# Two-layer heterogeneous graph transformer with typed attention over edges

A Trainium2 kernel in Tile, and a series of changes to it. Each change is traced through the code, then its result is given.

The kernel ranks nodes by type class and degree with one-hot matmuls, builds per-node edge lists, and fills the layer-0 key/value table `tabs[0]`. In the fast arm `edges` walks superblocks of up to four 128-node blocks: GpSimd gathers key/value rows into `kv`, and `weighed` multiplies their value halves by weights, reduces the products into `sums` and the weights into `den`. The query work of the next superblock and the `nodes` work of the previous one are Python generators in `work`, advanced by `tick` and drained by `rush`, so they fix the order in which instructions are traced. `nodes` applies the typed linear layer and the normalization, and in layer 0 it scatters `st` tiles into `tabs[1]`, which the layer-1 gathers read. Tile adds the semaphores and slot waits, and the first layer-1 gather carries a manual dependency on every entry of `puts`.

## The inputs

The reference program's inputs, by name, type and shape:

~~~text
x: float32 [6250, 128]
src: int32 [100000]
dst: int32 [100000]
edge_type_32: int32 [100000]
node_type_16: int32 [6250]
L0_gnn_Wk: float32 [2, 16, 128, 128]
L0_gnn_Wq: float32 [2, 16, 128, 128]
L0_gnn_Wv: float32 [2, 16, 128, 128]
L0_gnn_Wa: float32 [2, 16, 128, 128]
L0_gnn_Watt: float32 [2, 8, 32, 16, 16]
L0_gnn_Wmsg: float32 [2, 8, 32, 16, 16]
L0_gnn_pri: float32 [2, 8, 32]
L0_gnn_skip: float32 [2, 16]
L0_gnn_ln_g: float32 [2, 128]
L0_gnn_ln_b: float32 [2, 128]
L0_gnn_ff_w: float32 [128, 128]
L0_gnn_ff_b: float32 [128]
~~~

## The kernel

This version passes the check below. Parts that the changes do not touch are left out, as marked.

~~~python
from contextlib import ExitStack
import concourse.bass as bass
import concourse.tile as tile
from concourse import mybir
from concourse.bass import ds
from concourse.masks import make_identity
from concourse._compat import with_exitstack
F32 = mybir.dt.float32
BF16 = mybir.dt.bfloat16
I32 = mybir.dt.int32
AF = mybir.ActivationFunctionType
ALU = mybir.AluOpType
AX = mybir.AxisListType
PSUM = bass.MemoryType.PSUM
DRAM = bass.MemoryType.DRAM
P = 128
J = 17
BIG = 1.0e30
LN_EPS = 1e-5
SB = 4
NC = 4
BINS = P // NC
CH = 4
def bins_of_degrees(lam):
    return max(0, int(lam - 3.0 * lam ** 0.5))
# ... lines 26 to 69 left out
):
    nc = tc.nc
    N, D = out.shape
    NP = x.shape[0]
    NT = NP // P
    EC = src.shape[1]
    NCH = EC // J
    L, TY, _, _ = Wk.shape
    _, H, RT, HS, _ = Watt.shape
    HP = H // 2
    TG = RT // 16
    TC = TY // NC
    CB = -(-int(N / NC + 2.5 * (N / NC) ** 0.5) // P)
    NB = NC * CB
    NR = NB * P
    LOW = bins_of_degrees(P * EC / N)
    CT = slots_of_blocks(N / NC, P * EC / N, CB) * NC
    KB = [len(c) for c in CT]
    KO = [sum(KB[:b]) for b in range(NB)]
    KS = sum(KB)
    PAD = P * EC + P
    assert D == P and H * HS == D and H == 8 and HS == 16 and EC % J == 0 and NP > N and L == 2
    assert max(KB) * H + P <= 512 and max(KB) <= P and min(KB) >= CH and NR >= NP and NB <= P and TY == NC * TC
    keep = ctx.enter_context(tc.tile_pool(name="keep", bufs=1))
    wts = ctx.enter_context(tc.tile_pool(name="wts", bufs=1))
    dram = ctx.enter_context(tc.tile_pool(name="dram", bufs=1, space=DRAM))
    tabs = [dram.tile([NP * RT, 2 * D], F32, name=f"tab{l}") for l in range(L)]
    kvs = dram.tile([PAD, 1], I32, name="kvs")
    typed = dram.tile([NB, P], I32, name="typed")
    xrd = dram.tile([NR, D], F32, name="xrd")
    hrd = dram.tile([NR, D], F32, name="hrd")
    qrd = [dram.tile([NR, D], F32, name=f"qrd{l}") for l in range(L)]
    ident = keep.tile([P, P], F32, name="ident")
    make_identity(nc, ident)
    ell = keep.tile([P, KS], I32, name="ell")
    neg = keep.tile([P, KS], F32, name="neg")
    degr = keep.tile([P, NB], F32, name="degr")
    nonempty = keep.tile([P, NB], F32, name="nonempty")
    start = keep.tile([P, NB], I32, name="start")
    node = keep.tile([P, NB], I32, name="node")
    row2 = keep.tile([P, TG, NB], I32, name="row2")
    alpha = keep.tile([P, L, NB], F32, name="alpha")
    beta = keep.tile([P, L, NB], F32, name="beta")
    over = keep.tile([1, 1], I32, name="over")
    deepest = keep.tile([1, 1], I32, name="deepest")
    wkqv = wts.tile([P, 3, TY, D], F32, name="wkqv")
    wq0 = wts.tile([P, TY, D], F32, name="wq0")
    wa = wts.tile([P, TY, D], F32, name="wa")
    bdk = wts.tile([P, RT, 2 * HS], F32, name="bdk")
    bdv = wts.tile([P, RT, 2 * HS], F32, name="bdv")
    prit = wts.tile([P, RT], F32, name="prit")
    gt = wts.tile([P, L, D], F32, name="gt")
    bt = wts.tile([P, L, D], F32, name="bt")
    ffw = wts.tile([P, D], F32, name="ffw")
    ffb = wts.tile([1, D], F32, name="ffb")
    one_row = wts.tile([1, P], F32, name="one_row")
    def load_typed(to, w):
        nc.scalar.dma_start(to, w.rearrange("t d o -> d t o"))
    def load_edge_weights(l):
        nc.vector.memset(bdk, 0.0)
        nc.vector.memset(bdv, 0.0)
        for h in range(H):
            s = slice(h * HS, (h + 1) * HS)
            c = slice((h % 2) * HS, (h % 2 + 1) * HS)
            nc.scalar.dma_start(bdk[s, :, c], Watt[l, h].rearrange("t d o -> d t o"))
            nc.scalar.dma_start(bdv[s, :, c], Wmsg[l, h].rearrange("t d o -> d t o"))
            nc.scalar.dma_start(prit[s, :], pri[l, h:h + 1, :].to_broadcast([HS, RT]))
    def scale_edge_weights():
        nc.vector.tensor_scalar(prit, prit, 1.0 / float(HS) ** 0.5, None, op0=ALU.mult)
        nc.vector.tensor_tensor(bdk, bdk, prit.unsqueeze(2).to_broadcast([P, RT, 2 * HS]),
                                op=ALU.mult)
# ... lines 141 to 152 left out
    def superblocks(n):
        k = -(-n // SB)
        for c in range(k):
            yield n * c // k, n * (c + 1) // k - n * c // k
    def rows(ap, i0, k):
        return ap[i0 * P:(i0 + k) * P, :].rearrange("(i p) d -> p i d", p=P)
    def masked(pool, types, ntb, hT, n):
        for t in types:
            xm = pool.tile([P, SB * P], F32, name="xm", bufs=TC)
            nc.vector.scalar_tensor_tensor(xm[:, :n], ntb[:, :n], float(t), hT[:, :n],
                                           op0=ALU.is_equal, op1=ALU.mult)
            yield t, xm
    def typed_linear(pool, types, ntb, hT, n, outs):
        types = list(types)
        for t, xm in masked(pool, types, ntb, hT, n):
            for ps, w in outs:
                nc.tensor.matmul(ps[:, :n], w[:, t, :], xm[:, :n],
                                 start=(t == types[0]), stop=(t == types[-1]))
    def transposed(nps, src_of, k):
        tr = nps.tile([P, SB * P], F32, name="nb")
        for i in range(k):
            nc.tensor.transpose(tr[:, i * P:(i + 1) * P], src_of(i), ident)
        return tr
    def table_block(pool, ps_pool, kT, vT, i, share, bufs, store):
        for tg in range(TG):
            tt = slice(tg * 16, (tg + 1) * 16)
            st = pool.tile([P, 16, 2 * D], F32, name="st", bufs=bufs)
            for half, (yT, bd) in enumerate(((kT, bdk), (vT, bdv))):
                for hp in range(HP):
                    s = slice(hp * 2 * HS, (hp + 1) * 2 * HS)
                    pt = ps_pool.tile([P, SB * P], F32, name="nb").rearrange(
                        "p (t c) -> p t c", t=16)
                    nc.tensor.matmul(pt, yT[s, i * P:(i + 1) * P], bd[s, tt, :],
                                     start=True, stop=True)
                    c0 = half * D + hp * 2 * HS
                    to = st[:, :, c0:c0 + 2 * HS]
                    if hp in share:
                        nc.vector.tensor_copy(to, pt)
                    else:
                        nc.scalar.copy(to, pt)
                yield
            store(tg, st)
    prep = ctx.enter_context(ExitStack())
    pp = prep.enter_context(tc.tile_pool(name="prep", bufs=1))
    pp2 = prep.enter_context(tc.tile_pool(name="prep2", bufs=2))
    pps = prep.enter_context(tc.tile_pool(name="prep_ps", bufs=1, space=PSUM))
    dsti = pp.tile([P, EC], I32, name="dsti")
    srci = pp.tile([P, EC], I32, name="srci")
    eti = pp.tile([P, EC], I32, name="eti")
    kvi = pp.tile([P, EC], I32, name="kvi")
    nxt = pp.tile([P, 1], I32, name="nxt")
    nti = pp.tile([P, NT], I32, name="nti")
    nc.sync.dma_start(dsti, dst[0:P])
    nc.sync.dma_start(nxt, dst[1:P + 1, 0:1])
    nc.sync.dma_start(srci, src)
    nc.sync.dma_start(eti, etype)
    nc.sync.dma_start(nti, ntype.rearrange("(i p) -> p i", p=P))
    coli = pp.tile([P, P], I32, name="coli")
    nc.gpsimd.iota(coli, pattern=[[1, P]], base=0, channel_multiplier=0)
    rowi = pp.tile([P, 1], I32, name="rowi")
    nc.gpsimd.iota(rowi, pattern=[[0, 1]], base=0, channel_multiplier=1)
    nodef = pp.tile([P, NT], F32, name="nodef")
    nc.gpsimd.iota(nodef, pattern=[[P, NT]], base=0, channel_multiplier=1,
                   allow_small_or_imprecise_dtypes=True)
    colf = pp.tile([P, P], F32, name="colf")
    nc.vector.tensor_copy(colf, coli)
    rowf = pp.tile([P, 1], F32, name="rowf")
    nc.vector.tensor_copy(rowf, rowi)
    ones = pp.tile([P, P], F32, name="ones")
    nc.vector.memset(ones, 1.0)
    colb = pp.tile([P, P], BF16, name="colb")
    nc.vector.tensor_copy(colb, colf)
    below = pp.tile([P, P], F32, name="below")
    nc.vector.tensor_scalar(below, colf, rowf, None, op0=ALU.is_lt)
    above = pp.tile([P, P], F32, name="above")
    nc.vector.tensor_scalar(above, colf, rowf, None, op0=ALU.is_gt)
    nc.vector.scalar_tensor_tensor(kvi, srci, float(RT), eti, op0=ALU.mult, op1=ALU.add)
    falls = pp.tile([P, EC], F32, name="falls", tag="lo")
    nc.vector.tensor_tensor(falls[:, :EC - 1], dsti[:, :EC - 1], dsti[:, 1:], op=ALU.is_gt)
    nc.vector.tensor_tensor(falls[:, EC - 1:], dsti[:, EC - 1:], nxt, op=ALU.is_gt)
    nfalls = pp.tile([P, 1], F32, name="nfalls")
    nc.vector.tensor_reduce(nfalls, falls, axis=AX.X, op=ALU.add)
    nf_ps = pps.tile([1, 1], F32, name="ps")
    nc.tensor.matmul(nf_ps, nfalls, ones[:, 0:1], start=True, stop=True)
    nfi = pp.tile([1, 1], I32, name="nfi")
    nc.vector.tensor_copy(nfi, nf_ps)
    def degrees(got):
        loi = pp.tile([P, EC], I32, name="loi", tag="lo")
        hii = pp.tile([P, EC], I32, name="hii")
        lob = pp.tile([P, EC], BF16, name="lob")
        hib = pp.tile([P, EC], BF16, name="hib")
# ... lines 244 to 247 left out
        deg_ps = pps.tile([P, NT], F32, name="ps")
        for c in range(NCH):
            cols = slice(c * J, (c + 1) * J)
            ol = pp2.tile([P, J, P], BF16, name="ol")
            oh = pp2.tile([P, J, NT], BF16, name="oh")
# ... lines 253 to 257 left out
            for j in range(J):
                nc.tensor.matmul(deg_ps, ol[:, j, :], oh[:, j, :],
                                 start=(c == 0 and j == 0), stop=(c == NCH - 1 and j == J - 1))
            yield
        yield
        deg = pp.tile([P, NT], F32, name="deg")
        nc.vector.tensor_copy(deg, deg_ps)
        tot_ps = pps.tile([P, NT], F32, name="ps")
        nc.tensor.matmul(tot_ps, ones, deg, start=True, stop=True)
        tot = pp.tile([P, NT], F32, name="tot")
        yield
        nc.vector.tensor_copy(tot, tot_ps)
        pre_ps = pps.tile([P, NT], F32, name="ps")
        nc.tensor.matmul(pre_ps, above, deg, start=True, stop=True)
        ptr = pp.tile([P, NT], F32, name="ptr")
# ... lines 273 to 275 left out
        nc.vector.tensor_tensor(ptr, ptr, pre_ps, op=ALU.add)
        got.append((deg, ptr))
        yield
    unsorted = nc.values_load(nfi[0:1, 0:1], min_val=0, max_val=P * EC)
    cnt = dram.tile([NP + P, 1], I32, name="cnt")
    order = dram.tile([P * EC, 2], I32, name="order")
    with tc.If(unsorted > 0):
        found = []
        for _ in degrees(found):
            pass
        ptr = found[0][1]
        ptri = pp.tile([P, NT], I32, name="ptri")
        nc.vector.tensor_copy(ptri, ptr)
        nc.sync.dma_start(cnt[:NP, 0].rearrange("(i p) -> p i", p=P), ptri)
        with tc.For_i(0, EC, 1) as j:
            pair = pp.tile([P, 2], I32, name="pair")
            nc.vector.tensor_copy(pair[:, 0:1], dsti[:, ds(j, 1)])
            nc.vector.tensor_copy(pair[:, 1:2], kvi[:, ds(j, 1)])
            df = pp.tile([P, 1], F32, name="df")
            nc.vector.tensor_copy(df, pair[:, 0:1])
            c0 = pp.tile([P, 1], I32, name="c0")
# ... lines 297 to 299 left out
            dr_ps = pps.tile([P, P], F32, name="ps")
            nc.tensor.transpose(dr_ps, df.to_broadcast([P, P]), ident)
            same = pp.tile([P, P], F32, name="same")
            nc.vector.tensor_scalar(same, dr_ps, df, None, op0=ALU.is_equal)
            prior = pp.tile([P, P], F32, name="prior")
            nc.vector.tensor_tensor(prior, same, below, op=ALU.mult)
            n_same = pp.tile([P, 1], F32, name="n_same")
            nc.vector.tensor_reduce(n_same, same, axis=AX.X, op=ALU.add)
            n_prior = pp.tile([P, 1], F32, name="n_prior")
            nc.vector.tensor_reduce(n_prior, prior, axis=AX.X, op=ALU.add)
            c0f = pp.tile([P, 1], F32, name="c0f")
            nc.vector.tensor_copy(c0f, c0)
            pos = pp.tile([P, 1], I32, name="pos")
            nc.vector.tensor_tensor(pos, n_prior, c0f, op=ALU.add)
            c1 = pp.tile([P, 1], I32, name="c1")
            nc.vector.tensor_tensor(c1, n_same, c0f, op=ALU.add)
            last = pp.tile([P, 1], F32, name="last")
            nc.vector.tensor_scalar(last, n_prior, 1.0, n_same, op0=ALU.add, op1=ALU.is_equal)
            spare = pp.tile([P, 1], F32, name="spare")
# ... lines 319 to 321 left out
            to = pp.tile([P, 1], I32, name="to")
# ... lines 323 to 329 left out
        both = pp.tile([P, EC, 2], I32, name="both")
# ... lines 331 to 334 left out
    zrow = pp.tile([P, 1], I32, name="zrow")
    nc.vector.memset(zrow, 0)
    nc.sync.dma_start(kvs[P * EC:, :], zrow)
    zeros = pp.tile([P, 2 * D], F32, name="zeros")
    nc.vector.memset(zeros, 0.0)
    for r in range(N * RT, NP * RT, P):
        n = min(P, NP * RT - r)
        nc.sync.dma_start(tabs[1][r:r + n, :], zeros[:n])
    with tc.tile_pool(name="tp", bufs=2) as tp, \
            tc.tile_pool(name="tlin", bufs=1, space=PSUM) as tlin, \
            tc.tile_pool(name="tnb", bufs=5, space=PSUM) as tnb:
        def rank_order():
            found = []
            yield from degrees(found)
            deg, ptr = found[0]
            real = pp.tile([P, NT], F32, name="real")
            nc.vector.tensor_scalar(real, nodef, float(N), None, op0=ALU.is_lt)
            nc.vector.tensor_tensor(deg, deg, real, op=ALU.mult)
            clsi = pp.tile([P, NT], I32, name="clsi")
            nc.vector.tensor_single_scalar(clsi, nti, TC.bit_length() - 1,
                                           op=ALU.arith_shift_right)
            key = pp.tile([P, NT], F32, name="key")
            nc.vector.tensor_scalar(key, deg, float(LOW), 0.0, op0=ALU.subtract, op1=ALU.max)
            nc.vector.tensor_scalar(key, key, float(BINS - 1), float(BINS - 1),
                                    op0=ALU.min, op1=ALU.subtract)
            nc.vector.scalar_tensor_tensor(key, clsi, float(BINS), key,
                                           op0=ALU.mult, op1=ALU.subtract)
            none = pp.tile([P, NT], F32, name="none")
            nc.vector.tensor_scalar(none, real, -1.0, -float(NR + P), op0=ALU.add, op1=ALU.mult)
            nc.vector.tensor_tensor(key, key, none, op=ALU.add)
            def keys_of(i0, k):
                oc = pp2.tile([P, SB, P], F32, name="oc")
                nc.vector.tensor_tensor(
                    oc[:, :k], key[:, i0:i0 + k].unsqueeze(2).to_broadcast([P, k, P]),
                    colf.unsqueeze(1).to_broadcast([P, k, P]), op=ALU.is_equal)
                return oc
            hist_ps = pps.tile([P, NT], F32, name="ps")
# ... lines 372 to 378 left out
            hist = pp.tile([P, NT], F32, name="hist")
            nc.vector.tensor_copy(hist, hist_ps)
            tot = pp.tile([P, 1], F32, name="ctot")
            nc.vector.tensor_reduce(tot, hist, axis=AX.X, op=ALU.add)
            same = pp.tile([P, P], F32, name="sameclass")
            sh = BINS.bit_length() - 1
            cc = pp.tile([P, P], I32, name="cc")
            nc.vector.tensor_single_scalar(cc, coli, sh, op=ALU.arith_shift_right)
            rci = pp.tile([P, 1], I32, name="rci")
            nc.vector.tensor_single_scalar(rci, rowi, sh, op=ALU.arith_shift_right)
            rcf = pp.tile([P, 1], F32, name="rcf")
            nc.vector.tensor_copy(rcf, rci)
            nc.vector.tensor_scalar(same, cc, rcf, None, op0=ALU.is_equal)
            first = pp.tile([P, P], F32, name="firstkeys")
            nc.vector.tensor_tensor(first, same, above, op=ALU.mult)
            suf_ps = pps.tile([P, 1], F32, name="ps")
            nc.tensor.matmul(suf_ps, first, tot, start=True, stop=True)
            base = pp.tile([P, NT], F32, name="base")
# ... lines 397 to 399 left out
            suf = pp.tile([P, 1], F32, name="suf")
# ... lines 401 to 403 left out
            cls_ps = pps.tile([P, 1], F32, name="ps")
            nc.tensor.matmul(cls_ps, same, tot, start=True, stop=True)
            yield
            full = pp.tile([P, 1], F32, name="full")
            nc.vector.tensor_scalar(full, cls_ps, float(CB * P), None, op0=ALU.is_gt)
            nf2_ps = pps.tile([P, 1], F32, name="ps")
            nc.tensor.matmul(nf2_ps, ones, full, start=True, stop=True)
            yield
            fits = pp.tile([P, 1], F32, name="fits")
            nc.vector.tensor_scalar(fits, nf2_ps, 0.0, None, op0=ALU.is_le)
            yield
            rank = pp.tile([P, NT], F32, name="rank")
            for i0, k in superblocks(NT):
                oc = keys_of(i0, k)
                c_ps = pps.tile([P, SB, P], F32, name="ps")
# ... lines 419 to 431 left out
            ranki = pp.tile([P, NT], I32, name="ranki")
            nc.vector.tensor_copy(ranki, rank)
            parts = pp.tile([P, 2, NT], I32, name="parts")
            nc.vector.tensor_single_scalar(parts[:, 0], ranki, P - 1, op=ALU.bitwise_and)
            nc.vector.tensor_single_scalar(parts[:, 1], ranki, 7, op=ALU.arith_shift_right)
            partf = pp.tile([P, 2, NT], F32, name="partf")
            nc.vector.tensor_copy(partf, parts)
            say = pp.tile([P, NT, 4], F32, name="say")
            nc.vector.tensor_scalar(say[:, :, 0], nodef, 1.0, None, op0=ALU.add)
            for c, what in enumerate((ptr, deg, nti)):
                nc.vector.tensor_copy(say[:, :, 1 + c], what)
            yield
            say_ps = pps.tile([P, 4, NB], F32, name="ps")
            for i0, k in superblocks(NT):
                sl = slice(i0, i0 + k)
                ol = pp2.tile([P, SB, P], F32, name="rl", bufs=1)
# ... lines 448 to 450 left out
                oh = pp2.tile([P, SB, NB], F32, name="rh", bufs=1)
# ... lines 452 to 454 left out
                ov = pp2.tile([P, SB, 4, NB], F32, name="rv", bufs=1)
# ... lines 456 to 463 left out
            meta = pp.tile([P, 4, NB], F32, name="meta")
# ... lines 465 to 468 left out
            gap = pp.tile([P, NB], F32, name="gap")
# ... lines 470 to 472 left out
            nc.vector.tensor_scalar(node, meta[:, 0], -1.0, None, op0=ALU.add)
            for tg in range(TG):
                nc.vector.tensor_scalar(row2[:, tg], meta[:, 0], float(TG), float(tg - TG),
                                        op0=ALU.mult, op1=ALU.add)
            some = pp.tile([P, NB], I32, name="some")
            nc.vector.tensor_scalar(some, meta[:, 0], -1.0, float(NP - 1),
                                    op0=ALU.add, op1=ALU.min)
            ty_ps = pps.tile([NB, P], F32, name="ps")
            nc.tensor.transpose(ty_ps, meta[:, 3], ident)
            yield
            tyr = pp.tile([NB, P], I32, name="tyr")
# ... lines 484 to 486 left out
            for i0, k in superblocks(NB):
                for b in range(i0, i0 + k):
                    nc.gpsimd.indirect_dma_start(
                        out=ell[:, KO[b]:KO[b] + KB[b]], out_offset=None, in_=kvs[:],
                        in_offset=bass.IndirectOffsetOnAxis(ap=start[:, b:b + 1], axis=0))
                    nc.vector.tensor_scalar(neg[:, KO[b]:KO[b] + KB[b]], colf[:, :KB[b]],
                                            degr[:, b:b + 1], -BIG, op0=ALU.is_ge, op1=ALU.mult)
                yield
                xr = tp.tile([P, SB, D], F32, name="xr")
# ... lines 496 to 501 left out
            onehot = pp.tile([P, NB, TY], F32, name="onehot", tag="both")
# ... lines 503 to 505 left out
            for l in range(L):
                sk = pp2.tile([P, TY], F32, name="sk")
                nc.scalar.dma_start(sk, skip[l:l + 1, :].to_broadcast([P, TY]))
                nc.scalar.activation(sk, sk, AF.Sigmoid)
                oa = pp.tile([P, NB, TY], F32, name="oa", tag="hii")
# ... lines 511 to 517 left out
            room = pp.tile([P, NB], F32, name="room")
# ... lines 519 to 526 left out
            two = pp.tile([P, 2], F32, name="two")
# ... lines 528 to 531 left out
            two_ps = pps.tile([2, P], F32, name="ps")
            nc.tensor.transpose(two_ps, two, ident)
            yield
            most = pp.tile([2, 1], F32, name="most")
            nc.vector.tensor_reduce(most, two_ps, axis=AX.X, op=ALU.max)
            mt_ps = pps.tile([1, 2], F32, name="ps")
# ... lines 538 to 543 left out
        def linears0(got, i0, k):
            n = k * P
            hr = tp.tile([P, SB, D], F32, name="hr")
            nc.sync.dma_start(hr[:, :k], rows(x, i0, k))
            ntb = tp.tile([P, SB * P], I32, name="ntb")
# ... lines 549 to 551 left out
            tr = tlin.tile([P, SB * P], F32, name="l0")
            for i in range(k):
                nc.tensor.transpose(tr[:, i * P:(i + 1) * P], hr[:, i, :], ident)
            hT = tp.tile([P, SB * P], F32, name="hT")
            nc.scalar.copy(hT[:, :n], tr[:, :n])
            ps = [tlin.tile([P, SB * P], F32, name=f"l{i}") for i in range(2)]
            yield
            for t, xm in masked(tp, range(TY), ntb, hT, n):
                for i in range(2):
                    nc.tensor.matmul(ps[i][:, :n], wkqv[:, i, t, :], xm[:, :n],
                                     start=(t == 0), stop=(t == TY - 1))
                yield
            kT, vT = (tp.tile([P, SB * P], F32, name=f"yT{i}") for i in range(2))
            nc.scalar.copy(kT[:, :n], ps[0][:, :n])
            nc.scalar.copy(vT[:, :n], ps[1][:, :n])
            got.append((kT, vT))
            yield
        got = []
        sbs = list(superblocks(NT))
        for _ in linears0(got, *sbs[0]):
            next(ranking, None)
        for s, (i0, k) in enumerate(sbs):
            beside = linears0(got, *sbs[s + 1]) if s + 1 < len(sbs) else iter(())
            for i in range(k):
                def store(tg, st, b=i0 + i):
                    nc.sync.dma_start(
                        tabs[0].rearrange("(n g t) c -> g n (t c)", g=TG, t=16)[
                            tg, b * P:(b + 1) * P, :],
                        st.rearrange("p t c -> p (t c)"))
                for half, _ in enumerate(table_block(tp, tnb, *got[s], i, (1,), 3, store)):
                    next(beside, None)
                    if half % 4 == 3:
                        next(beside, None)
                    next(ranking, None)
            for _ in beside:
                pass
        for _ in ranking:
            pass
    prep.close()
    def arm(fast):
        puts = []
        STB = 3 if fast else 2
        ep = ctx2.enter_context(tc.tile_pool(name="ep", bufs=2))
        npl = ctx2.enter_context(tc.tile_pool(name="npl", bufs=1))
        qwp = ctx2.enter_context(tc.tile_pool(name="qwp", bufs=2, space=PSUM))
        accp = ctx2.enter_context(tc.tile_pool(name="accp", bufs=2, space=PSUM))
        nps = ctx2.enter_context(tc.tile_pool(name="nps", bufs=4, space=PSUM))
        sbs = []
        if fast:
            for c in range(NC):
                for i0, k in superblocks(CB):
                    sbs.append((c * CB + CB - i0 - k, k, range(c * TC, (c + 1) * TC)))
            sbs.sort(key=lambda sb: sb[0])
        else:
            sbs = [(i0, k, range(TY)) for i0, k in superblocks(NB)]
        def types_of(i0, k):
            ntb = npl.tile([P, SB * P], I32, name="ntb", bufs=3)
            nc.sync.dma_start(
                ntb[:, :k * P],
                typed.rearrange("b p -> (b p)")[i0 * P:(i0 + k) * P].unsqueeze(0)
                .to_broadcast([P, k * P]))
            return ntb
        def old_rows(of, i0, k):
            hr = npl.tile([P, SB, D], F32, name="hr", bufs=3)
            nc.sync.dma_start(hr[:, :k], rows(of, i0, k))
            return hr
        def q_rows(ps, k, tag):
            qT = npl.tile([P, SB * P], F32, name="qT")
            nc.scalar.copy(qT[:, :k * P], ps[:, :k * P])
            yield
            tq = transposed(nps, lambda i: qT[:, i * P:(i + 1) * P], k)
            q = ep.tile([P, SB, D], F32, name="q", tag=tag, bufs=2 if tag == "q" else 1)
            nc.scalar.copy(q[:, :k].rearrange("p i d -> p (i d)"), tq[:, :k * P])
            return q
        def queries0(got, i0, k, types):
            ntb, hr = types_of(i0, k), old_rows(xrd, i0, k)
            hT = transposed(nps, lambda i: hr[:, i, :], k)
            yield
            ps = nps.tile([P, SB * P], F32, name="nb")
            typed_linear(npl, types, ntb, hT, k * P, [(ps, wq0)])
            yield
            q = yield from q_rows(ps, k, "q")
            got.append((q, ntb, hr))
        def queries1(got, i0, k, types):
            q = ep.tile([P, SB, D], F32, name="q")
            nc.sync.dma_start(q[:, :k], rows(qrd[1], i0, k))
            got.append((q, types_of(i0, k), old_rows(hrd, i0, k)))
            yield
        def edges(l):
            queries = queries1 if l else queries0
            got, work = [], []
            for _ in queries(got, *sbs[0]):
                pass
            def spread(gen, steps, slots):
                work.append([gen, steps / slots, 0.0])
            def tick(n):
                if work:
                    w = work[0]
                    w[2] += w[1] * n
                    while w[2] >= 1.0:
                        w[2] -= 1.0
                        if next(w[0], work) is work:
                            work.pop(0)
                            break
            def rush(gen=None):
                while work and (gen is None or any(w[0] is gen for w in work)):
                    for _ in work.pop(0)[0]:
                        pass
            def slots(s):
                return sum(KB[b] for b in range(sbs[s][0], sbs[s][0] + sbs[s][1]))
            def query(s, i):
                qw = qwp.tile([P, 512], F32, name="qw")
                nc.scalar.copy(qw[:, :D], got[s][0][:, i, :])
                return qw
            def weighed(s, i, chunks, kvt, w, sums, den):
                nc.vector.tensor_reduce(den[:, i, :], w.rearrange("p k h -> p h k"),
                                        axis=AX.X, op=ALU.add)
                acc = accp.tile([P, CH, D], F32, name="acc")
                for (j0, j1), kv in zip(chunks, kvt):
                    c = j1 - j0
                    v = kv[:, :c, D:]
                    to = v if j0 else acc
                    nc.vector.tensor_tensor(
                        to.rearrange("p k (h d) -> p k h d", h=H),
# ... lines 676 to 680 left out
                nc.vector.tensor_reduce(sums[:, i, :], acc.rearrange("p k c -> p c k"),
                                        axis=AX.X, op=ALU.add)
                i0, k, _ = sbs[s]
                if i == k - 1:
                    hag = normalized(sums, den, i0, k)
                    nxt = min(s + 1, len(sbs) - 1)
                    spread(nodes(l, *sbs[s], hag, *got[s][1:]), (13 + 8 * k) if l == 0 else 12,
                           slots(nxt) - 0.5 * KB[sbs[nxt][0]])
            sums_of = None
            qw = query(0, 0)
            for s, (i0, k, types) in enumerate(sbs):
                asked = None
                if s + 1 < len(sbs):
                    asked = queries(got, *sbs[s + 1])
                    spread(asked, 6, 0.5 * KB[i0])
                sums = ep.tile([P, SB, D], F32, name="sums")
                den = ep.tile([P, SB, H], F32, name="den")
                for i in range(k):
                    b = i0 + i
                    K = KB[b]
                    a = ep.tile([P, max(KB), H], F32, name="a")
                    w = qw[:, D:D + K * H].rearrange("p (k h) -> p k h", h=H)
                    chunks = [(j, min(j + CH, K)) for j in range(0, K, CH)]
                    kvt = []
                    for j0, j1 in chunks:
                        kv = ep.tile([P, CH, 2 * D], F32, name="kv", bufs=12)
                        kvt.append(kv)
                        for j in range(j0, j1):
                            at = KO[b] + j
                            get = nc.gpsimd.indirect_dma_start(
                                out=kv[:, j - j0, :], out_offset=None, in_=tabs[l][:],
                                in_offset=bass.IndirectOffsetOnAxis(ap=ell[:, at:at + 1], axis=0))
                            if l == 1:
                                for put in puts:
                                    tc.add_manual_dep(
                                        get.ins, put.ins.name,
                                        mybir.DependencyInfo(mybir.DependencyClass.Sync,
                                                             mybir.DependencyReason.DATA),
# ... lines 719 to 731 left out
                    if sums_of:
                        for _ in sums_of:
                            pass
                    av = a[:, :K, :]
                    nc.vector.tensor_tensor(
                        av, av, neg[:, KO[b]:KO[b] + K].unsqueeze(2).to_broadcast([P, K, H]),
                        op=ALU.add)
                    m = ep.tile([P, H], F32, name="m")
# ... lines 740 to 745 left out
                    if i + 1 < k:
                        qw = query(s, i + 1)
                    elif asked:
                        rush(asked)
                        qw = query(s + 1, 0)
            for _ in sums_of:
                pass
            rush()
        def normalized(acc, den, i0, k):
            rd = ep.tile([P, SB, H], F32, name="rd")
            nc.vector.reciprocal(rd[:, :k], den[:, :k])
            nc.vector.tensor_tensor(
                rd[:, :k], rd[:, :k],
                nonempty[:, i0:i0 + k].unsqueeze(2).to_broadcast([P, k, H]), op=ALU.mult)
            hag = ep.tile([P, SB, D], F32, name="hag", bufs=1)
            nc.vector.tensor_tensor(
                hag[:, :k].rearrange("p i (h d) -> p (i h) d", h=H),
                acc[:, :k].rearrange("p i (h d) -> p (i h) d", h=H),
                rd[:, :k].rearrange("p i h -> p (i h)").unsqueeze(2).to_broadcast([P, k * H, HS]),
                op=ALU.mult)
            return hag
        def rstd_of(mv, k):
            v = npl.tile([P, SB], F32, name="v")
            nc.vector.tensor_scalar(v[:, :k], mv[:, :k, 1], LN_EPS, None, op0=ALU.add)
            gi = npl.tile([P, SB], I32, name="gi")
            nc.vector.tensor_single_scalar(gi[:, :k], v[:, :k].bitcast(I32), 1,
                                           op=ALU.arith_shift_right)
            ri = npl.tile([P, SB], I32, name="ri")
# ... lines 774 to 777 left out
            t = npl.tile([P, SB], F32, name="t")
# ... lines 779 to 784 left out
        def stats(mv, i, what):
            bn = npl.tile([P, 6], F32, name="bn", bufs=2)
            nc.vector.bn_stats(bn, what)
            nc.vector.bn_aggr(mv[:, i, :], bn)
        def nodes(l, i0, k, types, hag, ntb, hr):
            n = k * P
            last = l == L - 1
            final = fast and i0 + k == NB
            late = []
            def steps(gen):
                for _ in gen:
                    for _ in range(2):
                        for what in late:
                            what[0] -= 1
                        while late and late[0][0] <= 0:
                            late.pop(0)[1]()
                        yield
            hb = npl.tile([P, SB, D], F32, name="hb")
            for i in range(k):
                nc.scalar.activation(hb[:, i, :], hr[:, i, :], AF.Copy,
                                     scale=beta[:, l, i0 + i:i0 + i + 1])
            hT = transposed(nps, lambda i: hag[:, i, :], k)
            yield
            y = nps.tile([P, SB * P], F32, name="nb")
            typed_linear(npl, types, ntb, hT, n, [(y, wa)])
            yield
            th = npl.tile([P, SB * P], F32, name="th")
            nc.scalar.activation(th[:, :n], y[:, :n], AF.Tanh, scale=0.5)
            yield
            nc.vector.scalar_tensor_tensor(th[:, :n], th[:, :n], 1.0, y[:, :n],
                                           op0=ALU.add, op1=ALU.mult)
            t2 = transposed(nps, lambda i: th[:, i * P:(i + 1) * P], k)
            yield
            hs = npl.tile([P, SB, D], F32, name="hs")
            mv = npl.tile([P, SB, 2], F32, name="mv")
# ... lines 820 to 826 left out
            for i in range(k):
                nc.vector.scalar_tensor_tensor(hs[:, i, :], hs[:, i, :], mv[:, i, 0:1], gt[:, l],
                                               op0=ALU.subtract, op1=ALU.mult)
                nc.vector.scalar_tensor_tensor(hs[:, i, :], hs[:, i, :], rs[:, i:i + 1], bt[:, l],
                                               op0=ALU.mult, op1=ALU.add)
            hT = transposed(nps, lambda i: hs[:, i, :], k)
            yield
            if not last:
                if fast and i0 == 0:
                    scale_edge_weights()
                nc.sync.dma_start(rows(hrd, i0, k), hs[:, :k])
                ps = [nps.tile([P, SB * P], F32, name="nb") for _ in range(3)]
                typed_linear(npl, types, ntb, hT, n, [(ps[i], wkqv[:, i]) for i in range(3)])
                yield
                kT, vT = (npl.tile([P, SB * P], F32, name=f"kvT{i}") for i in range(2))
                for to, of in zip((kT, vT), ps):
                    nc.scalar.copy(to[:, :n], of[:, :n])
                q = yield from q_rows(ps[2], k, "qn")
                nc.sync.dma_start(rows(qrd[1], i0, k), q[:, :k])
                yield
                for i in range(k):
                    def scatter(tg, st, b):
                        put = nc.gpsimd.indirect_dma_start(
                            out=tabs[1].rearrange("(n t) c -> n (t c)", t=16),
                            out_offset=bass.IndirectOffsetOnAxis(ap=row2[:, tg, b:b + 1], axis=0),
                            in_=st.rearrange("p t c -> p (t c)"), in_offset=None,
                            bounds_check=NP * TG - 1, oob_is_err=False)
                        if fast:
                            for other in puts:
                                tc.declare_no_dep(put.ins, other.ins, reason="rows of other nodes")
                            puts.append(put)
                    def store(tg, st, b=i0 + i):
                        late.append([3, lambda: scatter(tg, st, b)])
                    yield from steps(table_block(ep, nps, kT, vT, i, (1, 3) if final else (),
                                                 STB, store))
                while late:
                    yield from steps(iter((0,)))
                return
            h2 = npl.tile([P, SB * P], F32, name="h2", tag="th")
            nc.scalar.copy(h2[:, :n], hT[:, :n])
            xr = npl.tile([P, SB, D], F32, name="xr", tag="hb")
            nc.sync.dma_start(xr[:, :k], rows(xrd, i0, k))
            f = nps.tile([P, SB * P], F32, name="nb")
# ... lines 870 to 877 left out
            o = npl.tile([P, SB, D], F32, name="o")
# ... lines 879 to 884 left out
            yield
            for i in range(0 if final else k):
                put_out(o, i0, i)
        def put_out(o, i0, i):
            b = i0 + i
            nc.gpsimd.indirect_dma_start(
                out=out, out_offset=bass.IndirectOffsetOnAxis(ap=node[:, b:b + 1], axis=0),
                in_=o[:, i, :], in_offset=None, bounds_check=N - 1, oob_is_err=False)
        def edges_any(l):
            with tc.tile_pool(name="sp", bufs=1) as sp:
                if l == 0:
                    for i0, k, types in sbs:
                        got = []
                        for _ in queries0(got, i0, k, types):
                            pass
                        nc.sync.dma_start(rows(qrd[0], i0, k), got[0][0][:, :k])
                qa = sp.tile([P, NB, D], F32, name="qa")
                nc.sync.dma_start(qa, qrd[l].rearrange("(b p) d -> p b d", p=P))
                acc = sp.tile([P, NB, D], F32, name="sacc")
                den = sp.tile([P, NB, H], F32, name="sden")
                m = sp.tile([P, NB, H], F32, name="sm")
                left = sp.tile([P, NB], F32, name="left")
                pos = sp.tile([P, NB], I32, name="pos")
# ... lines 908 to 913 left out
                with tc.For_i(0, rounds, 1):
                    for b in range(NB):
                        ki = sp.tile([P, 1], I32, name="ki", bufs=2)
# ... lines 917 to 919 left out
                        kv = sp.tile([P, 2 * D], F32, name="skv", bufs=2)
# ... lines 921 to 923 left out
                        off = sp.tile([P, 1], F32, name="off", bufs=2)
# ... lines 925 to 927 left out
                        e = sp.tile([P, 2, H], F32, name="se", bufs=2)
                        a = sp.tile([P, H], F32, name="sa", bufs=2)
# ... lines 930 to 932 left out
                        mn = sp.tile([P, H], F32, name="smn", bufs=2)
# ... lines 934 to 939 left out
                        nc.vector.tensor_tensor(den[:, b, :], den[:, b, :], e[:, 1], op=ALU.add)
                        for what, w in ((acc[:, b, :], e[:, 0]), (kv[:, D:], e[:, 1])):
                            v = what.rearrange("p (h d) -> p h d", h=H)
                            nc.vector.tensor_tensor(
                                v, v, w.unsqueeze(2).to_broadcast([P, H, HS]), op=ALU.mult)
                        nc.vector.tensor_tensor(acc[:, b, :], acc[:, b, :], kv[:, D:], op=ALU.add)
                    nc.vector.tensor_scalar(left, left, -1.0, None, op0=ALU.add)
                    nc.vector.tensor_scalar(pos, pos, 1.0, float(PAD - 1),
                                            op0=ALU.add, op1=ALU.min)
                nc.vector.tensor_scalar(den, den, 1e-30, None, op0=ALU.max)
                for i0, k, types in sbs:
                    hag = normalized(acc[:, i0:i0 + k], den[:, i0:i0 + k], i0, k)
                    for _ in nodes(l, i0, k, types, hag, types_of(i0, k),
                                   old_rows(hrd if l else xrd, i0, k)):
                        pass
        for l in range(L):
            if l == 0:
# ... lines 957 to 959 left out
                if not fast:
                    scale_edge_weights()
            else:
                load_typed(wa, Wa[1])
            if fast:
                edges(l)
            else:
                edges_any(l)
    full = nc.values_load(over[0:1, 0:1], min_val=0, max_val=1)
# ... lines 969 to 975 left out
_WEIGHTS = ['Wk', 'Wq', 'Wv', 'Wa', 'Watt', 'Wmsg', 'pri', 'skip', 'ln_g', 'ln_b', 'ff_w', 'ff_b']
def _padded(a, shape, fill):
    import numpy as _np
    a = _np.asarray(a)
    out = _np.full(shape, fill, a.dtype)
    out.reshape(-1)[:a.size] = a.reshape(-1)
    return out
def kernel(**inputs):
    import numpy as _np
    import concourse.bacc as _bacc
    from concourse.bass_utils import run_bass_kernel_spmd as _run
    n, d = inputs["x"].shape
    e = inputs["src"].shape[0]
# ... lines 989 to 1001 left out
    for name, a in given.items():
        arrays[f"in_{name}_dram"] = a
        args.append(nc.dram_tensor(f"in_{name}_dram", a.shape, mybir.dt.from_np(a.dtype),
                                   kind="ExternalInput").ap())
    args.append(nc.dram_tensor("out_0_dram", (n, d), F32, kind="ExternalOutput").ap())
# ... lines 1007 to 1011 left out
~~~

## The check

Each version is built for the chip and then run in the instruction-level simulator with its race detector on. The run must end, and the outputs must be finite and agree with the reference within bounds. A version can fail by a data race (a PSUM bank conflict among them), a semaphore race, a deadlock, NaN or inf, wrong values, a read of memory that it has not written, or a refusal by the build. The simulator fills memory that was never written with NaN and refuses most reads of bytes that still belong to an earlier tile. Tile gives a tile its slot at its first write; tiles of one tag take their slots in the order in which the code first writes them, while other ready work may be reordered; a deadlock over slots is found when the kernel is built.

## Change 1, to the kernel above

This one passes the check and is taken as given; some later changes start from it.

~~~diff
--- before.py
+++ after.py
@@ -684,7 +684,7 @@
                 if i == k - 1:
                     hag = normalized(sums, den, i0, k)
                     nxt = min(s + 1, len(sbs) - 1)
-                    spread(nodes(l, *sbs[s], hag, *got[s][1:]), (13 + 8 * k) if l == 0 else 12,
+                    spread(nodes(l, *sbs[s], hag, *got[s][1:]), (12 + 4 * k) if l == 0 else 12,
                            slots(nxt) - 0.5 * KB[sbs[nxt][0]])
             sums_of = None
             qw = query(0, 0)
~~~

## Change 2, on top of change 1

~~~diff
--- before.py
+++ after.py
@@ -615,12 +615,12 @@
             hr = npl.tile([P, SB, D], F32, name="hr", bufs=3)
             nc.sync.dma_start(hr[:, :k], rows(of, i0, k))
             return hr
-        def q_rows(ps, k, tag):
+        def q_rows(ps, k):
             qT = npl.tile([P, SB * P], F32, name="qT")
             nc.scalar.copy(qT[:, :k * P], ps[:, :k * P])
             yield
             tq = transposed(nps, lambda i: qT[:, i * P:(i + 1) * P], k)
-            q = ep.tile([P, SB, D], F32, name="q", tag=tag, bufs=2 if tag == "q" else 1)
+            q = ep.tile([P, SB, D], F32, name="q")
             nc.scalar.copy(q[:, :k].rearrange("p i d -> p (i d)"), tq[:, :k * P])
             return q
         def queries0(got, i0, k, types):
@@ -630,7 +630,7 @@
             ps = nps.tile([P, SB * P], F32, name="nb")
             typed_linear(npl, types, ntb, hT, k * P, [(ps, wq0)])
             yield
-            q = yield from q_rows(ps, k, "q")
+            q = yield from q_rows(ps, k)
             got.append((q, ntb, hr))
         def queries1(got, i0, k, types):
             q = ep.tile([P, SB, D], F32, name="q")
@@ -757,7 +757,7 @@
             nc.vector.tensor_tensor(
                 rd[:, :k], rd[:, :k],
                 nonempty[:, i0:i0 + k].unsqueeze(2).to_broadcast([P, k, H]), op=ALU.mult)
-            hag = ep.tile([P, SB, D], F32, name="hag", bufs=1)
+            hag = ep.tile([P, SB, D], F32, name="hag")
             nc.vector.tensor_tensor(
                 hag[:, :k].rearrange("p i (h d) -> p (i h) d", h=H),
                 acc[:, :k].rearrange("p i (h d) -> p (i h) d", h=H),
@@ -793,12 +793,11 @@
             late = []
             def steps(gen):
                 for _ in gen:
-                    for _ in range(2):
-                        for what in late:
-                            what[0] -= 1
-                        while late and late[0][0] <= 0:
-                            late.pop(0)[1]()
-                        yield
+                    for what in late:
+                        what[0] -= 1
+                    while late and late[0][0] <= 0:
+                        late.pop(0)[1]()
+                    yield
             hb = npl.tile([P, SB, D], F32, name="hb")
             for i in range(k):
                 nc.scalar.activation(hb[:, i, :], hr[:, i, :], AF.Copy,
@@ -841,7 +840,7 @@
                 kT, vT = (npl.tile([P, SB * P], F32, name=f"kvT{i}") for i in range(2))
                 for to, of in zip((kT, vT), ps):
                     nc.scalar.copy(to[:, :n], of[:, :n])
-                q = yield from q_rows(ps[2], k, "qn")
+                q = yield from q_rows(ps[2], k)
                 nc.sync.dma_start(rows(qrd[1], i0, k), q[:, :k])
                 yield
                 for i in range(k):
@@ -856,7 +855,7 @@
                                 tc.declare_no_dep(put.ins, other.ins, reason="rows of other nodes")
                             puts.append(put)
                     def store(tg, st, b=i0 + i):
-                        late.append([3, lambda: scatter(tg, st, b)])
+                        late.append([2, lambda: scatter(tg, st, b)])
                     yield from steps(table_block(ep, nps, kT, vT, i, (1, 3) if final else (),
                                                  STB, store))
                 while late:
~~~

The change puts the `q` tile of `nodes` under the two-slot tag of the queries, gives `hag` two slots, and makes `steps` yield once per table half with a `late` count of 2. Two things are to be checked: whether the `q` tiles of `queries0` and `nodes` can share two slots without a circular wait, and whether each `scatter` is issued before its `st` slot is needed again.

The queries of superblock s+1 enter `work` before `nodes` of s-1, so `tick` finishes them first. Both `q` slots then hold queries: that of s is read by `nc.scalar.copy(qw[:, :D], got[s][0][:, i, :])` up to its last block, that of s+1 later still. `nodes` writes its own `q` after seven printed yields. With 28 steps over 3.5 blocks, for four equal blocks, that is one block after its start, while `query(s, 3)` is untraced until block 2 ends.

This copy into `q` has `tq` ready and stands on ScalarE, which the fast arm's `tc.manual_schedule()` holds to its written order. It needs a third slot of two. The slot is freed by the last `query` of superblock s, a ScalarE copy written behind it, which `tc.manual_schedule()` does not let move ahead. `tq` holds one `nb` and three `pt` tiles the others, their ScalarE copies also behind, so the fourth `pt` matmul waits. The circle is closed.

The `late` count of 2 reaches zero before the second-next `st`, so that place holds.

Verdict: it deadlocks.

Result: the version deadlocked.

~~~text
DeadlockException: Deadlock detected!
Tile q_7682 (needed by I-7683, InstTensorCopy from kernel.py::624) is waiting for a slot of tag 'q' (without tag= or offset=, a tile's tag is its name) of pool 'ep' (bufs=2); all of that tag's slots are held by q_6960, q_7438.
Tile nb_7697 (needed by I-7698, InstMatmult from kernel.py::185) is waiting for a slot of tag 'nb' (without tag= or offset=, a tile's tag is its name) of pool 'nps' (bufs=4); all of that tag's slots are held by nb_7677, nb_7688, nb_7691, nb_7694.
If the tiles on a line above must be live at the same time, raise bufs= for their tag or give some of them another tag.
  line 1006, in kernel: with tile.TileContext(nc) as tc:
~~~

## Change 3, to the kernel above

~~~diff
--- before.py
+++ after.py
@@ -615,12 +615,12 @@
             hr = npl.tile([P, SB, D], F32, name="hr", bufs=3)
             nc.sync.dma_start(hr[:, :k], rows(of, i0, k))
             return hr
-        def q_rows(ps, k, tag):
+        def q_rows(ps, k):
             qT = npl.tile([P, SB * P], F32, name="qT")
             nc.scalar.copy(qT[:, :k * P], ps[:, :k * P])
             yield
             tq = transposed(nps, lambda i: qT[:, i * P:(i + 1) * P], k)
-            q = ep.tile([P, SB, D], F32, name="q", tag=tag, bufs=2 if tag == "q" else 1)
+            q = ep.tile([P, SB, D], F32, name="q")
             nc.scalar.copy(q[:, :k].rearrange("p i d -> p (i d)"), tq[:, :k * P])
             return q
         def queries0(got, i0, k, types):
@@ -630,7 +630,7 @@
             ps = nps.tile([P, SB * P], F32, name="nb")
             typed_linear(npl, types, ntb, hT, k * P, [(ps, wq0)])
             yield
-            q = yield from q_rows(ps, k, "q")
+            q = yield from q_rows(ps, k)
             got.append((q, ntb, hr))
         def queries1(got, i0, k, types):
             q = ep.tile([P, SB, D], F32, name="q")
@@ -645,18 +645,18 @@
             def spread(gen, steps, slots):
                 work.append([gen, steps / slots, 0.0])
             def tick(n):
-                if work:
-                    w = work[0]
+                for w in list(work):
                     w[2] += w[1] * n
-                    while w[2] >= 1.0:
+                    while w[2] >= 1.0 and w in work:
                         w[2] -= 1.0
                         if next(w[0], work) is work:
-                            work.pop(0)
-                            break
-            def rush(gen=None):
-                while work and (gen is None or any(w[0] is gen for w in work)):
-                    for _ in work.pop(0)[0]:
-                        pass
+                            work.remove(w)
+            def rush(gen):
+                for w in list(work):
+                    if gen is None or w[0] is gen:
+                        work.remove(w)
+                        for _ in w[0]:
+                            pass
             def slots(s):
                 return sum(KB[b] for b in range(sbs[s][0], sbs[s][0] + sbs[s][1]))
             def query(s, i):
@@ -750,14 +750,14 @@
                         qw = query(s + 1, 0)
             for _ in sums_of:
                 pass
-            rush()
+            rush(None)
         def normalized(acc, den, i0, k):
             rd = ep.tile([P, SB, H], F32, name="rd")
             nc.vector.reciprocal(rd[:, :k], den[:, :k])
             nc.vector.tensor_tensor(
                 rd[:, :k], rd[:, :k],
                 nonempty[:, i0:i0 + k].unsqueeze(2).to_broadcast([P, k, H]), op=ALU.mult)
-            hag = ep.tile([P, SB, D], F32, name="hag", bufs=1)
+            hag = ep.tile([P, SB, D], F32, name="hag")
             nc.vector.tensor_tensor(
                 hag[:, :k].rearrange("p i (h d) -> p (i h) d", h=H),
                 acc[:, :k].rearrange("p i (h d) -> p (i h) d", h=H),
@@ -793,12 +793,11 @@
             late = []
             def steps(gen):
                 for _ in gen:
-                    for _ in range(2):
-                        for what in late:
-                            what[0] -= 1
-                        while late and late[0][0] <= 0:
-                            late.pop(0)[1]()
-                        yield
+                    for what in late:
+                        what[0] -= 1
+                    while late and late[0][0] <= 0:
+                        late.pop(0)[1]()
+                    yield
             hb = npl.tile([P, SB, D], F32, name="hb")
             for i in range(k):
                 nc.scalar.activation(hb[:, i, :], hr[:, i, :], AF.Copy,
@@ -841,7 +840,7 @@
                 kT, vT = (npl.tile([P, SB * P], F32, name=f"kvT{i}") for i in range(2))
                 for to, of in zip((kT, vT), ps):
                     nc.scalar.copy(to[:, :n], of[:, :n])
-                q = yield from q_rows(ps[2], k, "qn")
+                q = yield from q_rows(ps[2], k)
                 nc.sync.dma_start(rows(qrd[1], i0, k), q[:, :k])
                 yield
                 for i in range(k):
@@ -856,7 +855,7 @@
                                 tc.declare_no_dep(put.ins, other.ins, reason="rows of other nodes")
                             puts.append(put)
                     def store(tg, st, b=i0 + i):
-                        late.append([3, lambda: scatter(tg, st, b)])
+                        late.append([2, lambda: scatter(tg, st, b)])
                     yield from steps(table_block(ep, nps, kT, vT, i, (1, 3) if final else (),
                                                  STB, store))
                 while late:
~~~

The change lets `tick` advance all queued generators, limits `rush` to the named one, merges the `q` tags, doubles `hag` and halves the yields of `steps`. Two things are to be checked: whether interleaved `nodes` and queries can take the `q` and `nb` slots in traced order without a circular wait, and whether one `nodes` is done with its single-slot `npl` tiles before the next writes them.

`spread(asked, 6, 0.5 * KB[i0])` gives the queries 12 steps per block, and `queries0` writes `q` at its fourth `next`, a third of a block in. `nodes` gets 45 steps over about 2.5 blocks, since superblock 1 has three, and writes its `q` after seven printed yields, about half a block after its later start. In superblock 1 the `q` tiles thus come as those of superblocks 1 and 2, then that of `nodes`. `query(1, 2)`, traced at the end of block 1, is still to come.

The two slots hold both queries. The ScalarE copy into the third `q` waits, and the fast arm's `tc.manual_schedule()` holds ScalarE to its written order. `query(1, 2)`, which frees the first slot, is a ScalarE copy written behind it, and `tc.manual_schedule()` does not let it move ahead. `tq` keeps one `nb`, three `pt` tiles keep the rest until their ScalarE copies behind the waiting one run, and the fourth `pt` matmul stops TensorE. Nothing can advance.

Of the single-slot `npl` tiles, `hb` and `th` have one writer here: only the `nodes` of superblock 0 is in `work`.

Verdict: it deadlocks.

Result: the version deadlocked.

~~~text
DeadlockException: Deadlock detected!
Tile q_7665 (needed by I-7666, InstTensorCopy from kernel.py::624) is waiting for a slot of tag 'q' (without tag= or offset=, a tile's tag is its name) of pool 'ep' (bufs=2); all of that tag's slots are held by q_6960, q_7438.
Tile nb_7678 (needed by I-7679, InstMatmult from kernel.py::185) is waiting for a slot of tag 'nb' (without tag= or offset=, a tile's tag is its name) of pool 'nps' (bufs=4); all of that tag's slots are held by nb_7660, nb_7669, nb_7672, nb_7675.
If the tiles on a line above must be live at the same time, raise bufs= for their tag or give some of them another tag.
  line 1006, in kernel: with tile.TileContext(nc) as tc:
~~~

## Change 4, on top of change 1

~~~diff
--- before.py
+++ after.py
@@ -793,12 +793,11 @@
             late = []
             def steps(gen):
                 for _ in gen:
-                    for _ in range(2):
-                        for what in late:
-                            what[0] -= 1
-                        while late and late[0][0] <= 0:
-                            late.pop(0)[1]()
-                        yield
+                    for what in late:
+                        what[0] -= 1
+                    while late and late[0][0] <= 0:
+                        late.pop(0)[1]()
+                    yield
             hb = npl.tile([P, SB, D], F32, name="hb")
             for i in range(k):
                 nc.scalar.activation(hb[:, i, :], hr[:, i, :], AF.Copy,
@@ -856,7 +855,7 @@
                                 tc.declare_no_dep(put.ins, other.ins, reason="rows of other nodes")
                             puts.append(put)
                     def store(tg, st, b=i0 + i):
-                        late.append([3, lambda: scatter(tg, st, b)])
+                        late.append([2, lambda: scatter(tg, st, b)])
                     yield from steps(table_block(ep, nps, kT, vT, i, (1, 3) if final else (),
                                                  STB, store))
                 while late:
~~~

The change makes `steps` yield once instead of twice per table half and lowers the `late` count of a scatter from 3 to 2. Two things are to be checked: whether each `scatter` still reads its `st` tile before `table_block` needs that slot again, with `STB` of 3 or 2, and whether `nodes` has issued its reads of the single `hag` slot before `normalized` writes it again.

`table_block` calls `store` after both halves of an `st` tile, and `store` appends an entry with count 2. The next tile yields once per half: `steps` lowers the count to 1 at its first half and to 0 at its second, where `late.pop(0)[1]()` traces the `scatter`. Only after that is the tile after next written. At most two `st` tiles are thus written and not yet scattered, which fits `STB` of 2 as well as 3. After the last block `while late:` passes twice through `steps(iter((0,)))`, so the last scatter is traced before the generator ends, and every wait for an `st` slot points to earlier work.

`hag` is read by `hT = transposed(nps, lambda i: hag[:, i, :], k)`, before the first `yield` of `nodes` and before any use of `steps`. `nodes` of s-1 stands in `work` behind the queries of s+1 and whatever `nodes` of s-2 has left. With `TG` of 2 and four equal blocks a generator now takes 28 `next` calls and is given 28 steps over 3.5 blocks, so at most a few steps are left over, and the first `next` of `nodes` of s-1 falls within superblock s. `normalized` writes the next `hag` in the first block of s+1, after those reads, and the single slot makes it wait for them.

Verdict: it passes the check.

Result: the version passed the check.

## Change 5, on top of change 4

~~~diff
--- before.py
+++ after.py
@@ -684,7 +684,7 @@
                 if i == k - 1:
                     hag = normalized(sums, den, i0, k)
                     nxt = min(s + 1, len(sbs) - 1)
-                    spread(nodes(l, *sbs[s], hag, *got[s][1:]), (12 + 4 * k) if l == 0 else 12,
+                    spread(nodes(l, *sbs[s], hag, *got[s][1:]), (13 + 8 * k) if l == 0 else 12,
                            slots(nxt) - 0.5 * KB[sbs[nxt][0]])
             sums_of = None
             qw = query(0, 0)
~~~

The change raises the step count given to `spread` for a layer-0 `nodes` generator from `12 + 4 * k` to `13 + 8 * k`, while `steps` yields once per table half. Two things are to be checked: whether the denser `nodes` work can take its `nb` and `st` slots beside the edge work without a circular wait, and whether `hag` is read before `normalized` writes its single slot again.

`tick` advances only `work[0]`, and `rush` pops from the front, so one generator takes its `nb` tiles to the end before another begins. The peak in `nodes` is `hT` with the three tiles of `ps`: four, equal to `bufs=4` of `nps`. They are read by the `xm` products and by the copies into `kT`, `vT` and `qT`, and each `pt` is copied directly after its matmul, so each release is traced before the slot's next taker. The edge tiles `qw` and `acc` come from `qwp` and `accp`. An `st` is scattered when its count of 2 reaches zero, at the second half of the following tile, so two are outstanding and `STB` is 3. A larger step count moves more of this sequence into one `tick` but leaves its order alone; none of these waits points forward.

The reads of `hag` are in the first `next` of `nodes`. With four equal blocks 45 steps fall on 3.5 blocks, about thirteen per block, so they are traced within superblock s. `normalized` writes the single slot again in the first block of s+1 and waits for those finished transposes.

Verdict: it passes the check.

Result: the version passed the check.
